# A change to a kernel

A Trainium2 kernel in raw Bass. Each change is traced through the code before it is run; then its result is given, and at the end why.

## The inputs

From the reference program:

~~~python
kernel_name = 'mk_macaron_d1_jaxref_r8_722041'
_drawn_inputs = setup_inputs
def setup_inputs(seed: int=0):
    np.random.seed(seed)
    _w = jnp.asarray
    def _L0_attn_setup():
        import jax, jax.numpy as jnp
        import numpy as np
        import math
        B, T, C = (4, 256, 128)
        H, DQK, DV = (16, 64, 64)
        key = jax.random.key(seed)
        k1, k2, k3, k4, k5 = jax.random.split(key, 5)
        x_q = jax.random.normal(k1, (B, T, C), dtype=jnp.float32)
        w_q = jax.random.normal(k2, (H, DQK, C), dtype=jnp.float32) / math.sqrt(C)
        w_k = jax.random.normal(k3, (H, DQK, C), dtype=jnp.float32) / math.sqrt(C)
        w_v = jax.random.normal(k4, (H, DV, C), dtype=jnp.float32) / math.sqrt(C)
        w_o = jax.random.normal(k5, (DV * H, C), dtype=jnp.float32) / math.sqrt(C)
        return {'x_q': x_q, 'w_q': w_q, 'w_k': w_k, 'w_v': w_v, 'w_o': w_o}
    _L0_attn_in = _L0_attn_setup()
    def _L0_ffn_setup():
        import jax, jax.numpy as jnp
        import numpy as np
        DIM = 128
        def _reference_tuple_inner(x, W_r, W_k, W_v, mu_r, mu_k):
            B, T, C = x.shape
            x_prev = jnp.concatenate([jnp.zeros((B, 1, C), x.dtype), x[:, :-1, :]], axis=1)
            xr = mu_r * x + (1.0 - mu_r) * x_prev
            xk = mu_k * x + (1.0 - mu_k) * x_prev
            r = jax.nn.sigmoid(jnp.einsum('btc,dc->btd', xr, W_r))
            k = jnp.einsum('btc,dc->btd', xk, W_k)
            k_act = jnp.square(jax.nn.relu(k))
            out = r * jnp.einsum('btc,dc->btd', k_act, W_v)
            new_state = x[:, -1, :]
            return (out, new_state)
        key = jax.random.key(seed)
        ks = jax.random.split(key, 6)
        B, T, C = (8, 256, DIM)
        x = jax.random.normal(ks[0], (B, T, C), dtype=jnp.float32)
        s = 1.0 / np.sqrt(C)
        W_r = jax.random.uniform(ks[1], (C, C), jnp.float32, -s, s)
        W_k = jax.random.uniform(ks[2], (C, C), jnp.float32, -s, s)
        W_v = jax.random.uniform(ks[3], (C, C), jnp.float32, -s, s)
        mu_r = jax.random.uniform(ks[4], (C,), jnp.float32)
        mu_k = jax.random.uniform(ks[5], (C,), jnp.float32)
        return {'x': x, 'W_r': W_r, 'W_k': W_k, 'W_v': W_v, 'mu_r': mu_r, 'mu_k': mu_k}
    _L0_ffn_in = _L0_ffn_setup()
    _d = {'L0_attn_x_q': _L0_attn_in['x_q'], 'L0_attn_w_q': _L0_attn_in['w_q'], 'L0_attn_w_k': _L0_attn_in['w_k'], 'L0_attn_w_v': _L0_attn_in['w_v'], 'L0_attn_w_o': _L0_attn_in['w_o'], 'L0_ffn_W_r': _L0_ffn_in['W_r'], 'L0_ffn_W_k': _L0_ffn_in['W_k'], 'L0_ffn_W_v': _L0_ffn_in['W_v'], 'L0_ffn_mu_r': _L0_ffn_in['mu_r'], 'L0_ffn_mu_k': _L0_ffn_in['mu_k']}
    _x0 = _d['L0_attn_x_q']
    _d['L0_attn_x_q'] = jax.random.normal(jax.random.fold_in(jax.random.key(seed), 1), (1, 2048, 128), dtype=_x0.dtype)
    del _x0
    return _d
def setup_inputs(seed=0):
    import zlib
    import numpy as np
    out = dict(_drawn_inputs(seed))
    spreads = {}
    factors = {'L0_ffn_W_r': 3.316, 'L0_ffn_mu_r': 6.571}
    for name, (base, spread) in spreads.items():
        noise = np.random.default_rng([zlib.crc32(name.encode()), seed]).standard_normal(out[name].shape)
        drawn = base * np.exp(spread * noise) if base else spread * noise
        out[name] = jnp.asarray(drawn.astype(out[name].dtype))
    for name, factor in factors.items():
        out[name] = (out[name] * factor).astype(out[name].dtype)
    return out
~~~

## The kernel

This version passes the check below. Parts that the changes do not touch are left out, as marked.

~~~python
import numpy as np
import concourse.bass as bass
from concourse import mybir
from contextlib import ExitStack
C = 128
T = 2048
H = 16
D = 64
PAIRS = H // 2
CH = 512
NC = T // CH
TB = 128
BPC = CH // TB
NT = T // TB
# ... lines 15 to 17 left out
UNITS = [(c, j, max(0, j - BPC * c) * TB) for c in range(NC) for j in range(BPC * (c + 1))]
NU = len(UNITS)
LAST = [UNITS.index((c, BPC * (c + 1) - 1, CH - TB)) for c in range(NC)]
PIECES = [(c, b, a, k) for c in range(NC) for b in range(BPC) for a in range(2) for k in range(c + 1)]
NM = len(PIECES)
LEAD = 42
NP = 4
ST_RING = 3
PROJ, MROW, SUMS, OUTP, RECIP, NORM = "proj", "mrow", "sums", "outp", "recip", "norm"
SIDE = {1: (SUMS, -1, 3, 0), 4: (MROW, 0, 2, 0), 5: (PROJ, 1, 0, 0), 7: (PROJ, 1, 0, 1),
        8: (OUTP, -1, 3, 0), 9: (SUMS, 0, 0, 0), 10: (PROJ, 1, 0, 2), 11: (PROJ, 1, 1, 0),
        13: (PROJ, 1, 1, 1), 14: (PROJ, 1, 1, 2), 15: (OUTP, 0, 0, 0), 16: (SUMS, 0, 1, 0),
        17: (PROJ, 1, 2, 0), 19: (PROJ, 1, 2, 1), 20: (MROW, 0, 3, 0), 21: (PROJ, 1, 2, 2),
        22: (OUTP, 0, 1, 0), 24: (MROW, 1, 0, 0), 25: (SUMS, 0, 2, 0), 31: (OUTP, 0, 2, 0),
        32: (MROW, 1, 1, 0), 33: (PROJ, 1, 3, 0), 35: (PROJ, 1, 3, 1), 36: (PROJ, 1, 3, 2)}
# ... lines 33 to 41 stand in the diff
    def ahead(self, k):
        return Pair(self.n + k, self.i, self.eng, self.bases)
    def parity(self):
        return self.n % 2
    def count(self, sem, per_pair, index, each=1):
        fixed = (per_pair * self.n + index + 1) * each
        if self.i is None:
            return fixed
        if sem.name not in self.bases:
            self.bases[sem.name] = self.eng.snap(self.i * (2 * per_pair * each))
        return self.bases[sem.name] + fixed
def wait(eng, sem, pair, per_pair, index, each=1):
    n = pair.count(sem, per_pair, index, each)
    if not (isinstance(n, int) and n <= 0):
        eng.wait_ge(sem, n)
# ... lines 57 to 63 left out
def macaron_kernel(nc, x_t, w_qkv, w_o, w_r, w_k, w_v, mu_r, mu_k, out_t):
# ... lines 65 to 67 left out
    with ctx:
        def sb(name, shape, dt=f32):
            return ctx.enter_context(nc.sbuf_tensor(name, shape, dt))
        def sem(name):
            return ctx.enter_context(nc.semaphore(name))
        x = sb("x", [C, T])
        xh = sb("xh", [C, T], f32r)
        xl = sb("xl", [C, T], f32r)
        keys1 = sb("keys1", [128, 2, NC, 2, CH], f32r)
# ... lines 77 to 83 stand in the diff
        part = sb("part", [128, 2, 2, CH])
        yn = sb("yn", [128, CH])
        lrow = sb("lrow", [128, CH])
        rcol = sb("rcol", [128, 8])
        icol = sb("icol", [128, 8])
        irow = sb("irow", [1, 2 * CH])
        yraw = sb("yraw", [128, CH])
        rb = sb("rb", [128, CH])
        w_raw = sb("w_raw", [C, 3 * 128])
        wh = sb("wh", [C, 3 * 128], f32r)
        wl = sb("wl", [C, 3 * 128], f32r)
        wo = sb("wo", [128, 2, C])
# ... lines 96 to 106 stand in the diff
        mean_w = sb("mean_w", [128, 128])
        eps = sb("eps", [128, 1])
        gate = sb("gate", [128, NU])
        wf = sb("wf", [C, 3, C])
        mu = sb("mu", [C, 2])
# ... lines 112 to 141 stand in the diff
        def slot_of(u):
            return u % NP
        def st_bank(tile):
            return tile % ST_RING
        @block.sync
        def _(sp):
            for c in range(NC):
                sp.dma_start(x[:, chunk(c)], x_t[:, chunk(c)]).then_inc(d_in[c], 16)
            sp.dma_start(wf[:, 0, :], w_r).then_inc(d_c, 16)
            sp.dma_start(wf[:, 1, :], w_k).then_inc(d_c, 16)
            sp.dma_start(wf[:, 2, :], w_v).then_inc(d_c, 16)
# ... lines 153 to 177 left out
            def spread(p, c):
                wait(sp, s_lr, p, NC, c)
                wait(sp, s_rc, p, NC, c - 1)
                for a in range(2):
                    sp.dma_start(rcol[D * a:D * a + D, :], lrow[D * a:D * a + 1, :]
                                 .rearrange("o (r t) -> o r t", t=8)).then_inc(d_l, 16)
                wait(sp, s_rc, p, NC, c)
                wait(sp, d_b, p, NC, c - 1, 32)
                sp.dma_start(irow[:, :].rearrange("o (r t) -> o r t", t=8), icol[:, :]).then_inc(d_i, 16)
                wait(sp, d_i, p, NC, c, 16)
                wait(sp, s_yn, p, NC, c - 1)
                for a in range(2):
                    sp.dma_start(rb[D * a:D * a + D, :], irow[0:1, a * CH:(a + 1) * CH]
                                 .unsqueeze(1).to_broadcast([1, D, CH])).then_inc(d_b, 16)
            zero = Pair(0)
# ... lines 193 to 198 left out
            def body(p):
                more = p.i is not None or p.n < PAIRS - 1
# ... lines 201 to 221 left out
                    operands(nxt, 2)
                    row_max(nxt, 0)
                spread(p, 2)
                if more:
# ... lines 226 to 287 stand in the diff
                    kind, p, c, k = tasks.pop()
                    if kind == PROJ:
                        if k < 2:
                            wait(pe, s_lo, p, 8, 2 * c + k)
# ... lines 292 to 302 stand in the diff
                        for n, (w, xx) in enumerate(((wh, xh), (wl, xh), (wh, xl))):
                            mm = pe.matmul(misc[:, :], w[:, k * 128:(k + 1) * 128], xx[:, chunk(c)],
                                           start=n == 0, stop=n == 2)
                    else:
                        for b in range(BPC):
                            t = BPC * c + b
                            for n, (w, xx) in enumerate(((wh, xh), (wl, xh), (wh, xl))):
                                mm = pe.matmul(misc[:, b * TB:(b + 1) * TB], xx[:, t * TB:(t + 1) * TB],
                                               w[:, 256:384], start=n == 0, stop=n == 2)
                    mm.then_inc(s_pj, 1)
# ... lines 313 to 315 left out
                elif kind == SUMS:
                    wait(pe, s_ac, p, NU, LAST[c])
                    wait(pe, s_pa, p, NU, LAST[c])
                    for a in range(2):
                        mm = pe.matmul(misc[D * a:D * a + D, :], ones[:, :], part[:, c % 2, a, :],
# ... lines 321 to 327 left out
            def piece(p, g):
# ... lines 329 to 336 left out
                mm = pe.matmul(bank[:, 0:width], qry1[:, c, a, b * TB:(b + 1) * TB],
                               keys1[:, p.parity(), k, a, 0:width], start=True, stop=k < c)
                if k == c:
                    mm = pe.matmul(bank[:, width - TB:width], identb[:, :], above[:, :],
# ... lines 341 to 354 left out
            def weighted(p, u):
# ... lines 356 to 359 left out
                wait(pe, s_ex, p, 2 * NU, 2 * u + 1)
                if j >= BPC * c:
                    wait(pe, s_mk, p, NT, BPC * c + j % BPC)
                for a in range(2):
                    mm = pe.matmul(ps[D * a:D * a + D, 3 + c % 2, off:CH],
                                   vals[:, p.parity() * NT + j, D * a:D * a + D],
                                   prob[:, slot_of(u), a, off:CH],
# ... lines 367 to 382 stand in the diff
                    g = 2 * u + LEAD
                    ahead, g = (p, g) if g < NM else (p.ahead(1), g - NM)
                    lead = ahead is p or more
                    scores(p, u, 0)
# ... lines 387 to 391 left out
                    elif p.n > 0:
                        weighted(p.ahead(-1), NU - 1)
                    if lead:
                        piece(ahead, g + 1)
                    if u in SIDE:
# ... lines 397 to 402 stand in the diff
                    tasks.append((kind, p.ahead(k), c, n))
            over_pairs(nc, pe, body)
            last = Pair(PAIRS - 1)
# ... lines 406 to 460 stand in the diff
                act.activation(wh[:, :], w_raw[:, :], ACT.Copy).then_inc(s_wh, 1)
            def task(kind, p, c, k):
                if kind == PROJ:
                    wait(act, s_pj, p, 12, 3 * c + k)
                    if k < 2:
                        if k == 0:
                            if c >= 2:
                                wait(act, d_a[c - 2], p, 1, 0, 192)
                            else:
                                wait(act, d_a[c + 2], p.ahead(-1), 1, 0, 192)
                        act.activation(high[:, c % 2, k, :], misc[:, :], ACT.Copy).then_inc(s_hv, 1)
                    else:
                        wait(act, s_pv, p.ahead(-2), NU, NU - 1)
                        v0 = p.parity() * NT + BPC * c
                        act.activation(vals[:, v0:v0 + BPC, :].rearrange("p b c -> p (b c)"), misc[:, :],
                                       ACT.Copy).then_inc(s_hv, 1)
                elif kind == MROW:
                    wait(act, s_mt, p, NC, c)
                    wait(act, d_m, p, NC, c - 1, 16)
                    act.activation(mrow[:, :], misc[0:8, 0:128], ACT.Copy).then_inc(s_mr, 1)
                elif kind == SUMS:
                    wait(act, s_sum, p, NC, c)
                    wait(act, d_l, p, NC, c - 1, 32)
                    act.activation(lrow[:, :], misc[:, :], ACT.Copy).then_inc(s_lr, 1)
                    wait(act, s_pv, p, NU, LAST[c])
# ... lines 486 to 495 stand in the diff
                    c, j, off = UNITS[u]
                    wait(act, s_pv, p, NU, u - NP)
                    wait(act, s_ac, p, NU, u - NP)
                    wait(act, s_pa, p, NU, u - NP)
                    for a in range(2):
                        wait(act, s_st, p, 2 * NU, 2 * u + a)
                        act.activation(prob[:, slot_of(u), a, off:CH], ps[:, st_bank(2 * u + a), off:CH],
                                       ACT.Exp, scale=SCALE).then_inc(s_ex, 1)
                    if u in SIDE:
                        kind, k, cc, n = SIDE[u]
                        if (k < 1 or more) and not (k < 0 and p.n == 0):
# ... lines 507 to 580 stand in the diff
                dve.tensor_tensor(wl[:, :], w_raw[:, :], wh[:, :].bitcast(f32), ALU.subtract)\
                    .then_inc(s_wl, 1)
            def task(kind, p, c, k):
                if kind == PROJ and k < 2:
                    wait(dve, s_hv, p, 12, 3 * c + k)
                    if k == 0:
                        if c >= 2:
                            wait(dve, d_a[c - 2], p, 1, 0, 192)
                        else:
                            wait(dve, d_a[c + 2], p.ahead(-1), 1, 0, 192)
                    dve.tensor_tensor(low[:, c % 2, k, :], misc[:, :], high[:, c % 2, k, :].bitcast(f32),
                                      ALU.subtract).then_inc(s_lo, 1)
                elif kind == RECIP:
                    wait(dve, d_l, p, NC, c, 32)
                    wait(dve, d_i, p, NC, c - 1, 16)
                    dve.reciprocal(icol[:, :], rcol[:, :]).then_inc(s_rc, 1)
                elif kind == NORM:
                    wait(dve, d_b, p, NC, c, 32)
                    wait(dve, s_yr, p, NC, c)
                    wait(dve, s_op, p, NC, c - 1)
                    dve.tensor_tensor(yn[:, :], yraw[:, :], rb[:, :], ALU.mult).then_inc(s_yn, 1)
                elif kind == OUTP:
                    wait(dve, s_op, p, NC, c)
                    wait(dve, s_xa, p, NC, c - NC)
                    dve.tensor_tensor(x[:, chunk(c)], x[:, chunk(c)], misc[:, :], ALU.add).then_inc(s_xa, 1)
# ... lines 606 to 611 left out
            def maxima(p, c):
                wait(dve, s_rd, p, NM, max(g for g in range(NM) if PIECES[g][0] == c))
                wait(dve, s_mt, p, NC, c - 2)
                dve.tensor_reduce(neg[:, c % 2, :], most[:, c % 2, :, 0:c + 1], AX.X, ALU.max,
                                  negate=True).then_inc(s_nm, 1)
            def sums(p, u):
# ... lines 618 to 624 left out
                if j == 1:
                    wait(dve, s_sum, p, NC, c - 2)
                    if off:
                        dve.tensor_copy(part[:, c % 2, :, 0:off], prob[:, s0, :, 0:off])
                    dve.tensor_tensor(part[:, c % 2, :, off:POOL_FROM], prob[:, s0, :, off:POOL_FROM],
                                      prob[:, s, :, off:POOL_FROM], ALU.add).then_inc(s_ac, 2)
                else:
                    wait(dve, s_ac, p, NU, u - 1)
                    dve.tensor_tensor(part[:, c % 2, :, off:POOL_FROM], part[:, c % 2, :, off:POOL_FROM],
                                      prob[:, s, :, off:POOL_FROM], ALU.add)\
# ... lines 635 to 649 stand in the diff
                        kind, k, c, n = steps[u]
                        if (k < 1 or more) and not (k < 0 and p.n == 0):
                            task(kind, p.ahead(k), c, n)
                if u in MAXIMA:
                    k, c = MAXIMA[u]
                    if k < 1 or more:
# ... lines 656 to 661 stand in the diff
                    g = 2 * u + LEAD
                    ahead, g = (p, g) if g < NM else (p.ahead(1), g - NM)
                    lead = ahead is p or more
                    if lead:
# ... lines 666 to 668 left out
                        sums(p, u - 1)
                    if lead:
                        piece(ahead, g + 1)
                sums(p, NU - 1)
# ... lines 673 to 683 stand in the diff
            pool.memset(above[:, :], 0.0).then_inc(s_pool, 1)
            pool.memset(ones[:, :], 1.0).then_inc(s_set, 1)
            pool.memset(mean_w[:, :], 1.0 / C).then_inc(s_set, 1)
            pool.memset(eps[:, :], EPS).then_inc(s_set, 1)
            pool.wait_ge(s_pool, 2)
            pool.wait_ge(s_set, 1)
            pool.affine_select(out=ident[:, :], in_=ident[:, :], compare_op=ALU.not_equal, fill=1.0,
                               base=0, pattern=[[-1, 128]], channel_multiplier=1).then_inc(s_set, 1)
            pool.affine_select(out=above[:, :], in_=above[:, :], compare_op=ALU.is_ge, fill=-1e30,
                               base=0, pattern=[[-1, 128]], channel_multiplier=1).then_inc(s_set, 1)
# ... lines 694 to 746 left out
~~~

## The check

Each version is built for the chip and then run in the instruction-level simulator with its race detector on. The run must end, and the outputs must be finite and agree with the reference within bounds. A version can fail by a data race, a semaphore race, a deadlock, NaN or inf, wrong values, a read of memory that it has not written, or a refusal by the build. The simulator fills memory that was never written with NaN and refuses most reads of bytes that still belong to an earlier tile.

## Change 1, to the kernel above

~~~diff
--- before.py
+++ after.py
@@ -33,9 +33,41 @@
 DVE_SIDE = {3: (RECIP, -1, 3, 0), 7: (NORM, -1, 3, 0), 11: (RECIP, 0, 0, 0), 14: (NORM, 0, 0, 0),
             18: (RECIP, 0, 1, 0), 21: (NORM, 0, 1, 0), 27: (RECIP, 0, 2, 0), 30: (NORM, 0, 2, 0)}
 SLOTS = sorted(SIDE)
-BEFORE = ([(PROJ, 0, c, k) for c in range(2) for k in range(3)] + [("max", 0, 8)] + [(MROW, 0, 0, 0)]
-          + [(PROJ, 0, 2, k) for k in range(3)] + [("max", 8, 24)] + [(MROW, 0, 1, 0)]
-          + [(PROJ, 0, 3, k) for k in range(3)] + [("max", 24, LEAD)])
+PE_START = [("mean", 0), ("mean", 1), ("mean", 2), ("mean", 3), ("var", 0), ("var", 1), ("spread", 0),
+            ("var", 2), ("spread", 1), ("var", 3), ("spread", 2), ("spread", 3), ("mixed", 0),
+            ("mixed", 1), ("value", 0), ("mixed", 2), ("value", 1), ("mean", 4), ("mixed", 3),
+            ("value", 2), ("mean", 5), ("var", 4), ("value", 3), ("var", 5), ("spread", 4),
+            ("mean", 6), ("spread", 5), ("var", 6), ("mean", 7), ("proj", 0, 0), ("spread", 6),
+            ("var", 7), ("proj", 0, 1), ("spread", 7), ("proj", 0, 2), ("proj", 1, 0), ("proj", 1, 1),
+            ("proj", 1, 2), ("proj", 2, 0), ("max", 0, 4), ("proj", 2, 1), ("max", 4, 8),
+            ("proj", 2, 2), ("mrow", 0), ("max", 8, 12), ("proj", 3, 0), ("max", 12, 16),
+            ("proj", 3, 1), ("max", 16, 24), ("proj", 3, 2), ("mrow", 1), ("max", 24, LEAD)]
+ACT_START = [("square", 0), ("square", 1), ("square", 2), ("square", 3), ("deviation", 0),
+             ("deviation", 1), ("deviation", 2), ("previous", 0), ("deviation", 3), ("previous", 1),
+             ("weights",), ("nonlinear", 0), ("previous", 2), ("nonlinear", 1), ("previous", 3),
+             ("nonlinear", 2), ("square", 4), ("nonlinear", 3), ("square", 5), ("deviation", 4),
+             ("deviation", 5), ("high", 0), ("square", 6), ("high", 1), ("deviation", 6),
+             ("square", 7), ("proj", 0, 0), ("deviation", 7), ("high", 2), ("proj", 0, 1),
+             ("high", 3), ("proj", 0, 2), ("proj", 1, 0), ("proj", 1, 1), ("proj", 1, 2),
+             ("proj", 2, 0), ("proj", 2, 1), ("proj", 2, 2), ("mrow", 0), ("proj", 3, 0),
+             ("proj", 3, 1), ("proj", 3, 2), ("mrow", 1)]
+DVE_START = [("center", 0), ("center", 1), ("center", 2), ("center", 3), ("inverse", 0),
+             ("inverse", 1), ("scale", 0), ("inverse", 2), ("scale", 1), ("mix", 0), ("inverse", 3),
+             ("scale", 2), ("mix", 1), ("scale", 3), ("weights",), ("mix", 2), ("update", 0),
+             ("mix", 3), ("update", 1), ("center", 4), ("update", 2), ("center", 5), ("inverse", 4),
+             ("update", 3), ("inverse", 5), ("scale", 4), ("center", 6), ("low", 0), ("scale", 5),
+             ("inverse", 6), ("center", 7), ("low", 1), ("proj", 0, 0), ("scale", 6),
+             ("inverse", 7), ("low", 2), ("proj", 0, 1), ("scale", 7), ("low", 3), ("proj", 1, 0),
+             ("proj", 1, 1), ("proj", 2, 0), ("max", 0, 4), ("proj", 2, 1), ("max", 4, 8),
+             ("neg", 0), ("max", 8, 12), ("proj", 3, 0), ("max", 12, 16), ("proj", 3, 1),
+             ("max", 16, 24), ("neg", 1), ("max", 24, LEAD)]
+END_FIRST = {0: 19, 1: 25, 2: 32}
+PE_END = {0: ("mean",), 1: ("var",), 2: ("spread",), 4: ("mixed",), 5: ("value",)}
+ACT_END = {1: ("deviation",), 4: ("gate",)}
+DVE_END = {0: ("center", "square"), 1: ("inverse",), 2: ("scale", "previous", "mix"),
+           4: ("relu2",), 5: ("update",)}
+def end_steps(steps, u):
+    return [(name, c) for c, u0 in END_FIRST.items() for name in steps.get(u - u0, ())]
 class Pair:
     def __init__(self, n, i=None, eng=None, bases=None):
         self.n, self.i, self.eng, self.bases = n, i, eng, bases
@@ -77,7 +109,8 @@
         keys2 = sb("keys2", [65, 2, NC, 2, CH], f32r)
         qry1 = sb("qry1", [128, NC, 2, CH], f32r)
         qry2 = sb("qry2", [65, NC, 2, CH], f32r)
-        vals = sb("vals", [128, 2 * NT, C])
+        vz = sb("vz", [128, 1 + 2 * NT * C])
+        vals = vz[:, 1:].rearrange("p (s c) -> p s c", c=C)
         high = sb("high", [128, 2, 2, CH], f32r)
         low = sb("low", [128, 2, 2, CH], f32r)
         prob = sb("prob", [128, NP, 2, CH])
@@ -96,11 +129,8 @@
         most = sb("most", [128, 2, 8, NC])
         neg = sb("neg", [128, 2, 8])
         mrow = sb("mrow", [8, 128], f32r)
-        rinv = sb("rinv", [128, 16])
-        rinvh = sb("rinvh", [128, 16], f32r)
-        rinvl = sb("rinvl", [128, 16], f32r)
+        rinv = sb("rinv", [128, 3 * NT])
         ident = sb("ident", [128, 128])
-        identr = sb("identr", [128, 128], f32r)
         identb = sb("identb", [128, 128], bf16)
         above = sb("above", [128, 128], bf16)
         ones = sb("ones", [128, D])
@@ -112,30 +142,50 @@
         omu = sb("omu", [C, 2])
         pflat = prob[:, :, :, :].rearrange("p s a t -> p (s a t)")
         aflat = part[:, :, :, :].rearrange("p s a t -> p (s a t)")
-        vflat = vals[:, :, :].rearrange("p s c -> p (s c)")
-        xc, sq = pflat[:, 0:T], pflat[:, T:2 * T]
-        xn = vflat[:, T - 1:2 * T]
+        hflat = high[:, :, :, :].rearrange("p s a t -> p (s a t)").bitcast(f32)
+        lflat = low[:, :, :, :].rearrange("p s a t -> p (s a t)").bitcast(f32)
+        xn = vz[:, 0:1 + T]
+        def piece_of(flat, n):
+            return flat[:, n * CH:(n + 1) * CH]
+        def xc(i):
+            return piece_of(pflat, i % NC) if i < 2 * NC else piece_of(hflat, 0)
+        def sq(i):
+            return piece_of(pflat, 4 + i % 2) if i < 2 * NC else piece_of(hflat, 1)
+        def mixed(i, n):
+            if i >= NC:
+                return piece_of(hflat, 2 + n)
+            return piece_of(pflat, 6 + n) if i % 2 == 0 else (lrow, yraw)[n][:, :]
+        def gate_of(i):
+            return piece_of(aflat, i % 2) if i < NC else piece_of(lflat, 0)
+        def act_of(i):
+            return piece_of(aflat, 2 + i % 2) if i < NC else piece_of(lflat, 1)
+        def gated(i):
+            return yn[:, :] if i < NC else piece_of(lflat, 2)
         ps = ctx.enter_context(nc.psum_tensor("ps", [128, 8, CH], f32))
         misc = ps[:, 7, :]
+        def norm_bank(i):
+            return i % NC if i < 2 * NC else 5
+        def mix_bank(i, n):
+            return 4 + n if i < NC else 6 - n
         s_set = sem("s_set")
         d_x, d_c, d_w, d_wo, d_m, d_out = (sem(n) for n in ("d_x", "d_c", "d_w", "d_wo", "d_m", "d_out"))
         d_in = [sem(f"d_in{c}") for c in range(NC)]
         d_a = [sem(f"d_a{c}") for c in range(NC)]
         l_mean, l_xc, l_sq, l_var, l_std, l_rs, l_sp, l_xn = (
             sem(n) for n in ("l_mean", "l_xc", "l_sq", "l_var", "l_std", "l_rs", "l_sp", "l_xn"))
-        l_hi, l_lo, l_t = sem("l_hi"), sem("l_lo"), sem("l_t")
-        f_t, f_mix, f_z, f_r, f_ka, f_v, f_x, f_k = (
-            sem(n) for n in ("f_t", "f_mix", "f_z", "f_r", "f_ka", "f_v", "f_x", "f_k"))
+        l_hi, l_lo = sem("l_hi"), sem("l_lo")
+        f_t, f_mix, f_z, f_r, f_ka, f_v, f_g, f_x, f_k = (
+            sem(n) for n in ("f_t", "f_mix", "f_z", "f_r", "f_ka", "f_v", "f_g", "f_x", "f_k"))
         s_omu = sem("s_omu")
         s_st, s_mx, s_pv, s_pj, s_mt, s_sum, s_op = (
             sem(n) for n in ("s_st", "s_mx", "s_pv", "s_pj", "s_mt", "s_sum", "s_op"))
         s_ex, s_hv, s_mr, s_lr, s_yr, s_wh = (
             sem(n) for n in ("s_ex", "s_hv", "s_mr", "s_lr", "s_yr", "s_wh"))
         d_l, d_i, d_b = (sem(n) for n in ("d_l", "d_i", "d_b"))
-        s_rd, s_nm, s_ac, s_lo, s_rc, s_yn, s_xa, s_wl, s_ri = (
-            sem(n) for n in ("s_rd", "s_nm", "s_ac", "s_lo", "s_rc", "s_yn", "s_xa", "s_wl", "s_ri"))
+        s_rd, s_nm, s_ac, s_lo, s_rc, s_yn, s_xa, s_wl = (
+            sem(n) for n in ("s_rd", "s_nm", "s_ac", "s_lo", "s_rc", "s_yn", "s_xa", "s_wl"))
         s_mk, s_pa = sem("s_mk"), sem("s_pa")
-        l_t2, l_t3, s_pool = (sem(n) for n in ("l_t2", "l_t3", "s_pool"))
+        s_pool = sem("s_pool")
         block = ctx.enter_context(nc.Block())
         def chunk(c):
             return slice(c * CH, (c + 1) * CH)
@@ -226,62 +276,57 @@
                     row_max(nxt, 1)
                     operands(nxt, 3)
             over_pairs(nc, sp, body)
-            spread(Pair(PAIRS - 1), NC - 1)
             for c in range(NC):
                 sp.wait_ge(f_x, NC + c + 1)
                 sp.dma_start(out_t[:, chunk(c)], x[:, chunk(c)]).then_inc(d_out, 16)
             sp.wait_ge(d_out, 16 * NC)
         @block.tensor
         def _(pe):
-            def norm(k):
-                for c in range(NC):
-                    if k == 0:
+            def normal(step, i):
+                c = i % NC
+                if step == "mean":
+                    if i < NC:
                         pe.wait_ge(d_in[c], 16)
-                    elif k == 1:
-                        pe.wait_ge(f_x, c + 1)
+                    elif i < 2 * NC:
+                        pe.wait_ge(f_x, i - NC + 1)
                     else:
                         pe.wait_ge(s_xa, NC * (PAIRS - 1) + c + 1)
-                    pe.matmul(ps[:, c, :], mean_w[:, :], x[:, chunk(c)], start=True, stop=True)\
-                        .then_inc(l_mean, 1)
-                for c in range(NC):
-                    pe.wait_ge(l_sq, NC * k + c + 1)
+                        if i == 2 * NC:
+                            pe.wait_ge(s_rd, NM * PAIRS)
+                        else:
+                            pe.wait_ge(f_x, i - NC)
+                    pe.matmul(ps[:, norm_bank(i), :], mean_w[:, :], x[:, chunk(c)],
+                              start=True, stop=True).then_inc(l_mean, 1)
+                elif step == "var":
+                    pe.wait_ge(l_sq, i + 1)
                     for b in range(BPC):
-                        t = BPC * c + b
-                        mm = pe.matmul(ps[:, 4, t:t + 1], sq[:, t * TB:(t + 1) * TB], mean_w[:, 0:1],
+                        mm = pe.matmul(ps[:, norm_bank(i), b:b + 1], sq(i)[:, b * TB:(b + 1) * TB],
+                                       mean_w[:, 0:1], start=True, stop=True)
+                    mm.then_inc(l_var, 1)
+                else:
+                    pe.wait_ge(l_rs, i + 1)
+                    for b in range(BPC):
+                        t = BPC * i + b
+                        mm = pe.matmul(ps[:, norm_bank(i), b * TB:(b + 1) * TB],
+                                       rinv[:, t:t + 1].to_broadcast([128, 128]), ident[:, :],
                                        start=True, stop=True)
-                    mm.then_inc(l_var, 1)
-                pe.wait_ge(l_rs, k + 1)
-                for c in range(NC):
-                    for b in range(BPC):
-                        t = BPC * c + b
-                        for n, part_ in enumerate((rinvh, rinvl)):
-                            mm = pe.matmul(ps[:, c, b * TB:(b + 1) * TB],
-                                           part_[:, t:t + 1].to_broadcast([128, 128]), identr[:, :],
-                                           start=n == 0, stop=n == 1)
                     mm.then_inc(l_sp, 1)
-            def feed_forward(k):
-                def values(c):
-                    pe.wait_ge(f_ka, NC * k + c + 1)
-                    pe.matmul(ps[:, c, :], wf[:, 2, :], aflat[:, (2 + c % 2) * CH:(3 + c % 2) * CH],
-                              start=True, stop=True).then_inc(f_v, 1)
-                for c in range(NC):
-                    s = c % 2
-                    base = (1 - s) * T
+            def feed_forward(step, i):
+                if step == "mixed":
                     for n in range(2):
-                        pe.wait_ge(f_mix, 2 * (NC * k + c) + n + 1)
-                        if c >= 2:
-                            pe.wait_ge((f_r, f_k)[n], NC * k + c - 1)
-                        pe.matmul(ps[:, 4 + 2 * n + s, :], wf[:, n, :],
-                                  pflat[:, base + (2 + n) * CH:base + (3 + n) * CH],
+                        pe.wait_ge(f_mix, 2 * i + n + 1)
+                        if 0 < i < NC:
+                            pe.wait_ge((f_r, f_k)[n], i)
+                        pe.matmul(ps[:, mix_bank(i, n), :], wf[:, n, :], mixed(i, n),
                                   start=True, stop=True).then_inc(f_z, 1)
-                    if c:
-                        values(c - 1)
-                values(NC - 1)
-            pe.wait_ge(s_set, 5)
-            pe.wait_ge(d_c, 48)
-            norm(0)
-            feed_forward(0)
-            norm(1)
+                else:
+                    pe.wait_ge(f_ka, i + 1)
+                    if i >= NC:
+                        pe.wait_ge(f_r, i + 1)
+                    elif i:
+                        pe.wait_ge(f_g, i)
+                    pe.matmul(ps[:, 6, :], wf[:, 2, :], act_of(i), start=True, stop=True)\
+                        .then_inc(f_v, 1)
             tasks = []
             def bank_free():
                 if tasks:
@@ -292,11 +337,16 @@
                         else:
                             wait(pe, s_hv, p, 12, 3 * c + 2)
                     else:
-                        wait(pe, {MROW: s_mr, SUMS: s_lr, OUTP: s_xa}[kind], p, NC, c)
+                        if kind == SUMS and p.n == PAIRS - 1 and c == NC - 1:
+                            kind = RECIP
+                        wait(pe, {MROW: s_mr, SUMS: s_lr, RECIP: s_rc, OUTP: s_xa}[kind], p, NC, c)
             def task(kind, p, c, k):
                 bank_free()
                 tasks.append((kind, p, c, k))
                 if kind == PROJ:
+                    if p.i is None and p.n == 0 and k == 0:
+                        pe.wait_ge(l_hi, c + 1)
+                        pe.wait_ge(l_lo, c + 1)
                     if c == 0 and k == 0:
                         wait(pe, s_wl, p, 1, 0)
                     if k < 2:
@@ -367,16 +417,29 @@
                                    start=j == 0, stop=u == LAST[c])
                 mm.then_inc(s_pv, 1)
             zero = Pair(0)
-            pe.wait_ge(s_set, 6)
-            for c in range(NC):
-                pe.wait_ge(l_lo, c + 1)
-            pe.wait_ge(l_hi, NC)
-            for what, *rest in BEFORE:
-                if what == "max":
+            pe.wait_ge(s_set, 5)
+            for what, *rest in PE_START:
+                if what in ("mean", "var", "spread"):
+                    normal(what, rest[0])
+                elif what in ("mixed", "value"):
+                    if rest[0] == 0 and what == "mixed":
+                        pe.wait_ge(d_c, 48)
+                    feed_forward(what, rest[0])
+                elif what == "max":
+                    if rest[0] == 0:
+                        pe.wait_ge(f_x, NC)
                     for g in range(*rest):
                         piece(zero, g)
-                else:
-                    task(what, zero, rest[1], rest[2])
+                elif what == "proj":
+                    task(PROJ, zero, *rest)
+                else:
+                    task(MROW, zero, rest[0], 0)
+            pe.wait_ge(s_set, 6)
+            def end_step(step, c):
+                if step in ("mixed", "value"):
+                    feed_forward(step, NC + c)
+                else:
+                    normal(step, 2 * NC + c)
             def body(p):
                 more = p.i is not None or p.n < PAIRS - 1
                 for u in range(NU):
@@ -397,6 +460,9 @@
                         kind, k, c, n = SIDE[u]
                         if (k < 1 or more) and not (k < 0 and p.n == 0):
                             task(kind, p.ahead(k), c, n)
+                    if not more:
+                        for step, c in end_steps(PE_END, u):
+                            end_step(step, c)
                 if more:
                     tasks.clear()
                     kind, k, c, n = SIDE[SLOTS[-1]]
@@ -406,55 +472,50 @@
             weighted(last, NU - 1)
             for kind in (SUMS, OUTP):
                 task(kind, last, NC - 1, 0)
-            norm(2)
-            feed_forward(1)
+            for steps in PE_END.values():
+                for step in steps:
+                    end_step(step, NC - 1)
         @block.scalar
         def _(act):
-            def norm(k):
-                for c in range(NC):
-                    act.wait_ge(l_xc, NC * k + c + 1)
-                    act.activation(sq[:, chunk(c)], xc[:, chunk(c)], ACT.Square).then_inc(l_sq, 1)
-                act.wait_ge(l_var, NC * (k + 1))
-                act.activation(rinv[:, :], ps[:, 4, 0:NT], ACT.Sqrt, bias=eps[:, 0:1]).then_inc(l_std, 1)
-            def feed_forward(k):
-                def nonlinear(c):
-                    s = c % 2
-                    act.wait_ge(f_z, 2 * (NC * k + c) + 1)
-                    if c >= 2:
-                        act.wait_ge(f_x, NC * k + c - 1)
-                    act.activation(aflat[:, s * CH:(s + 1) * CH], ps[:, 4 + s, :], ACT.Sigmoid)\
+            def step(what, i):
+                c = i % NC
+                if what == "square":
+                    act.wait_ge(l_xc, i + 1)
+                    if i >= 2:
+                        act.wait_ge(l_var, i - 1)
+                    act.activation(sq(i), xc(i), ACT.Square).then_inc(l_sq, 1)
+                elif what == "deviation":
+                    act.wait_ge(l_var, i + 1)
+                    act.activation(rinv[:, BPC * i:BPC * (i + 1)], ps[:, norm_bank(i), 0:BPC], ACT.Sqrt,
+                                   bias=eps[:, 0:1]).then_inc(l_std, 1)
+                elif what == "high":
+                    act.wait_ge(l_xn, NC + i + 1)
+                    act.activation(xh[:, chunk(c)], xn[:, 1 + c * CH:1 + (c + 1) * CH], ACT.Copy)\
+                        .then_inc(l_hi, 1)
+                elif what == "previous":
+                    act.wait_ge(s_omu, 1)
+                    act.wait_ge(l_xn, i + 1)
+                    if i >= 2:
+                        act.wait_ge(f_z, 2 * (i - 1))
+                    for n in range(2):
+                        act.activation(mixed(i, n), xn[:, c * CH:(c + 1) * CH], ACT.Copy,
+                                       scale=omu[:, n:n + 1]).then_inc(f_t, 1)
+                elif what == "gate":
+                    act.wait_ge(f_z, 2 * i + 1)
+                    if i >= 2:
+                        act.wait_ge(f_x, i - 1 if i < NC else i)
+                    act.activation(gate_of(i), ps[:, mix_bank(i, 0), :], ACT.Tanh, scale=0.5)\
                         .then_inc(f_r, 1)
-                    act.wait_ge(f_z, 2 * (NC * k + c) + 2)
-                    if c >= 2:
-                        act.wait_ge(f_v, NC * k + c - 1)
-                    if NC * k + c:
-                        act.wait_ge(f_ka, NC * k + c)
-                    act.activation(rb[:, :], ps[:, 6 + s, :], ACT.Relu).then_inc(f_k, 1)
-                    act.wait_ge(f_k, NC * k + c + 1)
-                    act.activation(aflat[:, (2 + s) * CH:(3 + s) * CH], rb[:, :], ACT.Square)\
-                        .then_inc(f_ka, 1)
-                for c in range(NC):
-                    base = (1 - c % 2) * T
-                    act.wait_ge(l_xn, NC * (2 * k) + (c + 1 if c == 0 else NC))
-                    if c >= 2:
-                        act.wait_ge(f_mix, 2 * (NC * k + c - 1))
-                        act.wait_ge(f_z, 2 * (NC * k + c - 1))
-                    for n in range(2):
-                        act.activation(pflat[:, base + n * CH:base + (n + 1) * CH],
-                                       xn[:, c * CH:(c + 1) * CH], ACT.Copy, scale=omu[:, n:n + 1])\
-                            .then_inc(f_t, 1)
-                    if c:
-                        nonlinear(c - 1)
-                nonlinear(NC - 1)
-            act.wait_ge(s_set, 5)
-            act.wait_ge(s_omu, 1)
-            norm(0)
-            feed_forward(0)
-            norm(1)
-            for c in range(NC):
-                act.wait_ge(l_xn, NC + c + 1)
-                act.activation(xh[:, chunk(c)], xn[:, 1 + c * CH:1 + (c + 1) * CH], ACT.Copy)\
-                    .then_inc(l_hi, 1)
+                else:
+                    step("gate", i)
+                    act.wait_ge(f_z, 2 * i + 2)
+                    if i >= 2:
+                        act.wait_ge(f_v, i - 1)
+                    if i:
+                        act.wait_ge(f_ka, i)
+                    act.activation(rb[:, :], ps[:, mix_bank(i, 1), :], ACT.Relu).then_inc(f_k, 1)
+                    act.wait_ge(f_k, i + 1)
+                    act.activation(act_of(i), rb[:, :], ACT.Square).then_inc(f_ka, 1)
             def split_weights(p):
                 wait(act, d_w, p, 1, 0, 16)
                 wait(act, s_pj, p.ahead(-1), 12, 11)
@@ -486,10 +547,16 @@
                     wait(act, s_yn, p, NC, c - 1)
                     act.activation(yraw[:, :], ps[:, 3 + c % 2, :], ACT.Copy).then_inc(s_yr, 1)
             zero = Pair(0)
-            split_weights(zero)
-            for what, *rest in BEFORE:
-                if what != "max":
-                    task(what, zero, rest[1], rest[2])
+            act.wait_ge(s_set, 5)
+            for what, *rest in ACT_START:
+                if what == "weights":
+                    split_weights(zero)
+                elif what == "proj":
+                    task(PROJ, zero, *rest)
+                elif what == "mrow":
+                    task(MROW, zero, rest[0], 0)
+                else:
+                    step(what, rest[0])
             def body(p):
                 more = p.i is not None or p.n < PAIRS - 1
                 for u in range(NU):
@@ -507,74 +574,71 @@
                             task(kind, p.ahead(k), cc, n)
                     if u == 4 and more:
                         split_weights(p.ahead(1))
+                    if not more:
+                        for what, c in end_steps(ACT_END, u):
+                            step(what, (NC if what == "gate" else 2 * NC) + c)
             over_pairs(nc, act, body)
-            task(SUMS, Pair(PAIRS - 1), NC - 1, 0)
-            norm(2)
-            feed_forward(1)
+            step("deviation", 3 * NC - 1)
+            step("gate", 2 * NC - 1)
         @block.vector
         def _(dve):
-            def norm(k):
-                for c in range(NC):
-                    if k == 1:
-                        dve.wait_ge(f_x, c + 1)
-                    if k == 2:
-                        dve.wait_ge(s_xa, NC * (PAIRS - 1) + c + 1)
-                    dve.wait_ge(l_mean, NC * k + c + 1)
-                    dve.tensor_tensor(xc[:, chunk(c)], x[:, chunk(c)], ps[:, c, :], ALU.subtract)\
+            def step(what, i):
+                c = i % NC
+                if what == "center":
+                    if i >= NC:
+                        if i < 2 * NC:
+                            dve.wait_ge(f_x, i - NC + 1)
+                        else:
+                            dve.wait_ge(s_xa, NC * (PAIRS - 1) + c + 1)
+                    dve.wait_ge(l_mean, i + 1)
+                    dve.tensor_tensor(xc(i), x[:, chunk(c)], ps[:, norm_bank(i), :], ALU.subtract)\
                         .then_inc(l_xc, 1)
-                dve.wait_ge(l_std, k + 1)
-                dve.reciprocal(rinv[:, :], rinv[:, :]).then_inc(s_ri, 1)
-                reciprocals[0] += 1
-                dve.wait_ge(s_ri, reciprocals[0])
-                dve.tensor_copy(rinvh[:, :], rinv[:, :]).then_inc(l_t, 1)
-                dve.wait_ge(l_t, k + 1)
-                dve.tensor_tensor(rinvl[:, :], rinv[:, :], rinvh[:, :].bitcast(f32), ALU.subtract)\
-                    .then_inc(l_rs, 1)
-                for c in range(NC):
-                    dve.wait_ge(l_xc, NC * k + c + 1)
-                    dve.wait_ge(l_sp, NC * k + c + 1)
-                    dve.tensor_tensor(xn[:, 1 + c * CH:1 + (c + 1) * CH], xc[:, chunk(c)], ps[:, c, :],
-                                      ALU.mult).then_inc(l_xn, 1)
-            reciprocals = [0]
-            def feed_forward(k):
-                def update(c):
-                    s = c % 2
-                    dve.wait_ge(f_v, NC * k + c + 1)
-                    dve.wait_ge(f_r, NC * k + c + 1)
-                    if NC * k + c:
-                        dve.wait_ge(f_x, NC * k + c)
-                    dve.tensor_tensor(yn[:, :], ps[:, c, :], aflat[:, s * CH:(s + 1) * CH], ALU.mult)\
-                        .then_inc(l_t2, 1)
-                    dve.wait_ge(l_t2, NC * k + c + 1)
-                    dve.scalar_tensor_tensor(x[:, chunk(c)], yn[:, :], 0.5, x[:, chunk(c)], ALU.mult,
+                elif what == "square":
+                    dve.wait_ge(l_xc, i + 1)
+                    dve.tensor_tensor(sq(i), xc(i), xc(i), ALU.mult).then_inc(l_sq, 1)
+                elif what == "inverse":
+                    dve.wait_ge(l_std, i + 1)
+                    dve.reciprocal(rinv[:, BPC * i:BPC * (i + 1)], rinv[:, BPC * i:BPC * (i + 1)])\
+                        .then_inc(l_rs, 1)
+                elif what == "scale":
+                    dve.wait_ge(l_xc, i + 1)
+                    dve.wait_ge(l_sp, i + 1)
+                    if NC <= i < 2 * NC - 1:
+                        dve.wait_ge(f_t, 2 * (i - NC) + 4)
+                    dve.tensor_tensor(xn[:, 1 + c * CH:1 + (c + 1) * CH], xc(i),
+                                      ps[:, norm_bank(i), :], ALU.mult).then_inc(l_xn, 1)
+                elif what == "low":
+                    dve.wait_ge(l_hi, i + 1)
+                    dve.tensor_tensor(xl[:, chunk(c)], xn[:, 1 + c * CH:1 + (c + 1) * CH],
+                                      xh[:, chunk(c)].bitcast(f32), ALU.subtract).then_inc(l_lo, 1)
+                elif what == "previous":
+                    dve.wait_ge(l_xn, 2 * NC + c + 1)
+                    for n in range(2):
+                        dve.tensor_scalar(mixed(i, n), xn[:, c * CH:(c + 1) * CH], omu[:, n:n + 1],
+                                          None, ALU.mult).then_inc(f_t, 1)
+                elif what == "mix":
+                    for n in range(2):
+                        dve.wait_ge(f_t, 2 * i + n + 1)
+                        dve.scalar_tensor_tensor(mixed(i, n), xn[:, 1 + c * CH:1 + (c + 1) * CH],
+                                                 mu[:, n:n + 1], mixed(i, n), ALU.mult, ALU.add)\
+                            .then_inc(f_mix, 1)
+                elif what == "relu2":
+                    dve.wait_ge(f_z, 2 * i + 2)
+                    dve.tensor_scalar(piece_of(lflat, 3), ps[:, mix_bank(i, 1), :], 0.0, None, ALU.max)\
+                        .then_inc(f_k, 1)
+                    dve.wait_ge(f_k, i + 1)
+                    dve.tensor_tensor(act_of(i), piece_of(lflat, 3), ps[:, mix_bank(i, 1), :],
+                                      ALU.mult).then_inc(f_ka, 1)
+                else:
+                    dve.wait_ge(f_v, i + 1)
+                    dve.wait_ge(f_r, i + 1)
+                    if i:
+                        dve.wait_ge(f_x, i)
+                    dve.scalar_tensor_tensor(gated(i), gate_of(i), 1.0, ps[:, 6, :], ALU.add, ALU.mult)\
+                        .then_inc(f_g, 1)
+                    dve.wait_ge(f_g, i + 1)
+                    dve.scalar_tensor_tensor(x[:, chunk(c)], gated(i), 0.25, x[:, chunk(c)], ALU.mult,
                                              ALU.add).then_inc(f_x, 1)
-                for c in range(NC):
-                    base = (1 - c % 2) * T
-                    if c >= 2:
-                        dve.wait_ge(f_z, 2 * (NC * k + c - 1))
-                    dve.wait_ge(l_xn, NC * (2 * k) + c + 1)
-                    for n in range(2):
-                        dve.wait_ge(f_t, 2 * (NC * k + c) + n + 1)
-                        dve.scalar_tensor_tensor(pflat[:, base + (2 + n) * CH:base + (3 + n) * CH],
-                                                 xn[:, 1 + c * CH:1 + (c + 1) * CH], mu[:, n:n + 1],
-                                                 pflat[:, base + n * CH:base + (n + 1) * CH],
-                                                 ALU.mult, ALU.add).then_inc(f_mix, 1)
-                    if c:
-                        update(c - 1)
-                update(NC - 1)
-            dve.wait_ge(s_set, 5)
-            dve.tensor_copy(identr[:, :], ident[:, :])
-            dve.tensor_copy(identb[:, :], ident[:, :])
-            dve.memset(vflat[:, T - 1:T], 0.0)
-            dve.wait_ge(d_x, 32)
-            dve.tensor_scalar(omu[:, :], mu[:, :], -1.0, 1.0, ALU.mult, ALU.add).then_inc(s_omu, 1)
-            norm(0)
-            feed_forward(0)
-            norm(1)
-            for c in range(NC):
-                dve.wait_ge(l_hi, c + 1)
-                dve.tensor_tensor(xl[:, chunk(c)], xn[:, 1 + c * CH:1 + (c + 1) * CH],
-                                  xh[:, chunk(c)].bitcast(f32), ALU.subtract).then_inc(l_lo, 1)
             def split_weights(p):
                 wait(dve, s_wh, p, 1, 0)
                 wait(dve, s_pj, p.ahead(-1), 12, 11)
@@ -635,15 +699,28 @@
                         .then_inc(s_ac, 2 if u == LAST[c] - 1 else 1)
             MAXIMA = {3: (0, 2), 19: (0, 3), 23: (1, 0), 31: (1, 1)}
             zero = Pair(0)
-            split_weights(zero)
-            for what, *rest in BEFORE:
-                if what == "max":
+            dve.memset(vz[:, 0:1], 0.0)
+            dve.wait_ge(s_set, 5)
+            dve.tensor_copy(identb[:, :], ident[:, :])
+            for what, *rest in DVE_START:
+                if what == "weights":
+                    split_weights(zero)
+                elif what == "max":
                     for g in range(*rest):
                         piece(zero, g)
-                    if rest[1] < LEAD:
-                        maxima(zero, 0 if rest[1] == 8 else 1)
-                else:
-                    task(what, zero, rest[1], rest[2])
+                elif what == "neg":
+                    maxima(zero, rest[0])
+                elif what == "proj":
+                    task(PROJ, zero, *rest)
+                else:
+                    step(what, rest[0])
+                if (what, rest) == ("center", [NC - 1]):
+                    dve.wait_ge(d_x, 32)
+                    dve.tensor_scalar(omu[:, :], mu[:, :], -1.0, 1.0, ALU.mult, ALU.add)\
+                        .then_inc(s_omu, 1)
+            def end_step(what, c):
+                norm = what in ("center", "square", "inverse", "scale")
+                step(what, (2 * NC if norm else NC) + c)
             def side(p, u, more):
                 for steps in (SIDE, DVE_SIDE):
                     if u in steps:
@@ -656,6 +733,9 @@
                         maxima(p.ahead(k), c)
                 if u == 4 and more:
                     split_weights(p.ahead(1))
+                if not more:
+                    for what, c in end_steps(DVE_END, u):
+                        end_step(what, c)
             def body(p):
                 more = p.i is not None or p.n < PAIRS - 1
                 for u in range(NU):
@@ -673,11 +753,17 @@
                 side(p, NU - 1, more)
             over_pairs(nc, dve, body)
             last = Pair(PAIRS - 1)
-            for kind in (RECIP, NORM, OUTP):
-                task(kind, last, NC - 1, 0)
-            dve.memset(vflat[:, T - 1:T], 0.0).then_inc(l_t3, 1)
-            norm(2)
-            feed_forward(1)
+            c = NC - 1
+            wait(dve, s_sum, last, NC, c)
+            dve.reciprocal(rb[:, :], misc[:, :]).then_inc(s_rc, 1)
+            wait(dve, s_rc, last, NC, c)
+            wait(dve, s_pv, last, NU, NU - 1)
+            wait(dve, s_op, last, NC, c - 1)
+            dve.tensor_tensor(yn[:, :], ps[:, 3 + c % 2, :], rb[:, :], ALU.mult).then_inc(s_yn, 1)
+            task(OUTP, last, c, 0)
+            for steps in DVE_END.values():
+                for what in steps:
+                    end_step(what, c)
         @block.gpsimd
         def _(pool):
             pool.memset(ident[:, :], 0.0).then_inc(s_pool, 1)
~~~

### Trace

1. Hunks, in diff order.
 - Tables `PE_START`, `ACT_START`, `DVE_START`, `PE_END`, `ACT_END`, `DVE_END` and `END_FIRST` replace `BEFORE`.
 - `vals` becomes a view of `vz` from column 1.
 - `rinv` grows to 48 columns; `rinvh`, `rinvl` and `identr` go.
 - `xc`, `sq`, `mixed`, `gate_of`, `act_of` and `gated` place temporaries in `prob`, `part`, `high`, `low`, `lrow`, `yraw` and `yn`; `norm_bank` and `mix_bank` pick banks of `ps`.
 - `f_g` is added; `l_t`, `l_t2`, `l_t3` and `s_ri` go.
 - SP loses the last `spread`.
 - PE: per-chunk `normal` and `feed_forward`, `RECIP` in `bank_free`, `l_hi`/`l_lo` waits in PROJ, and `s_set` 6 moved later.
 - ACT: `step`, Tanh gate, no last SUMS.
 - DVE: `step`, end steps in `side`, direct reciprocal of `misc` for the last chunk.

2. Space and shape. `vz` adds 4 bytes per partition, `rinv` adds 128, and the removals exceed that. `xn = vz[:, 0:2049]`, so chunk c at `1 + c*CH` is exactly `vals` slots 4c..4c+3, parity 0. `rinv` index 4i+4 reaches 48 at i=11, in bounds.

3. Does pair 0's value projection overwrite live `xn`? ACT writes `vals` slots 4c.. after `s_pj`, and PE's PROJ with k=0 waits `l_hi >= c+1` and `l_lo >= c+1`. Both later readers of chunk c have finished. The `previous` readers finished before `update`. Closed. At the end pair 7 uses parity 1; pair 6's last read is `weighted(p.ahead(-1), NU - 1)` at u=0 of pair 7, before `s_xa` of that pair.

4. Column 0: DVE's `memset(vz[:, 0:1])` is first on its queue, ACT reads it after `l_xn >= 1`, and nothing writes it again because `vals` starts at column 1. It still holds zero for the second feed-forward.

5. Start order, norm 0. PE runs mean 0-3, var 0, var 1, spread 0. ACT square 2 needs `l_var` 1 and square 3 needs 2; both come before spread 0. Spread 0 needs `l_rs` 1, from inverse 0, from deviation 0, which follows square 3. Deviation 2 needs var 2, after spread 0; DVE needs it only after scale 0. Inverse 3 follows mix 0, which needs `previous` 0 (`l_xn` 1, `s_omu`), ahead of deviation 3 on ACT. No cycle.

6. Feed-forward at the start. mix 2 needs `f_t` 6 from `previous` 2, after nonlinear 0, which needs `f_z` 2 from mixed 0. PE mixed 2 needs `f_r`/`f_k` 2 from nonlinear 1, after `previous` 2. value 1 needs `f_g` 1, from update 0, whose `f_v` 1 was issued before mixed 2. value 3 needs `f_g` 3: update 2 precedes center 5 and inverse 4 on DVE. No cycle.

7. Norm 1 mixed with projections. Inverse 6 needs deviation 6, after high 1 (`l_xn` 6, from scale 5, which precedes inverse 6). PE proj(0,0) follows mean 7 and needs low 0, already issued; proj(0,1) needs `s_lo` 1, ahead of which DVE needs only low 1. High 3 needs scale 7, whose spread 7 follows proj(0,1). These complete.

8. PE then runs proj(2,0), max 0-3, proj(2,1), max 4-7, proj(2,2), mrow 0. DVE has proj(2,0), max, proj(2,1), max, neg 0 in step. `d_a[0]` needs only chunk 0's projections. The initial SP operand calls are left out; pieces 8-23 use only chunks 0 and 1, so row maxima before later operands would still be servable.

9. Does moving `s_set` 6 past the pieces expose `above` or `identb`? Printed Pool increments give ones 1, mean_w 2, eps 3, ident 4, above 5; PE waits 5 first. `identb` is copied by DVE before any update, and PE waits `f_x >= NC` at the first piece. The sixth increment's target is left out; PE takes it before the scores.

10. Start-phase banks and buffers. Banks 0-3 serve norms 0 and 1: mean 4 waits `f_x` 1, after scale 0. mixed i waits for ACT's reads of banks 4 and 5. `sq(i)` is rewritten after `l_var >= i-1`; `mixed(i)` after `f_z >= 2(i-1)`; `act_of` after `f_v >= i-1`; `gate_of` after `f_x >= i-1`. Scale 4 overwriting `xn` waits `f_t` 4, which covers `previous` 1's read of column 512; scale 7 needs only `f_t` 8, already waited by mix 3.

11. End phase. NM=80 and LEAD=42, so pair 7's last pieces fall at u=18; mean 8 at u=19 waits `s_rd` 640 before taking bank 5. Bank 5 then passes mean, center, var, deviation, spread, scale, mixed n=1, relu2; mean 9 waits `f_x` 5. Bank 6 passes mixed n=0, gate, then value after `f_r >= 5`. Those two engines never hold the same bank unordered.

12. `high` and `low` reused at the end: pair 7 projects nothing ahead because `more` is false, and its operand DMAs feed pieces completed before `s_rd` 640. `hflat` 1 is rewritten by DVE square 9 after inverse 8, hence after var 8's read. `hflat` 2-3 are rewritten after relu2 waited `f_z`; `lflat` 1 after update waited `f_v`.

13. End deadlock trial, chunk 0: 19 mean/center/square, 20 var/deviation/inverse, 21 spread/scale/mix, 23 mixed/gate/relu2, 24 value/update. PE mean 9 at u=25 needs update 4 at DVE step 24, whose sums need exponentials already issued. Chunk 2's `s_xa` comes from OUTP at 31, before 32. No cycle.

14. Last normalisation. SUMS writes 64 equal rows per head, so `reciprocal(rb, misc)` gives each row's divisor. `bank_free` waits `s_rc` 32 for it; DVE waits `s_pv` 320 before reading bank 4, one PSUM input. `rb`'s last DMA write was seen through `d_b` by NORM. Nobody waits for the missing last `s_lr`.

15. Arithmetic. Sigmoid(z) = 0.5(tanh(z/2)+1), so 0.25·(tanh+1)·v equals the earlier 0.5·r·v. max(z,0)·z is relu squared. The fp32 spread against `ident` yields the reciprocal per column. Shared counters `l_sq`, `f_t`, `f_k`, `f_ka` pass from ACT's counts to DVE's only after ACT's are all consumed. The new operands are fp32 in legal memories: as the Trainium skill's PSUM page requires, no VectorE instruction has two PSUM tensors.

16. Forecast: a pass is expected. The riskiest access is the reuse of banks 5 and 6 during pair 7, closed by `pe.wait_ge(s_rd, NM * PAIRS)` and `pe.wait_ge(f_x, i - NC)`. Remaining doubt lies in the left-out SP and Pool lines.

Verdict before the run: it passes the check (chance of passing: 83 in 100).

### Result

The version passed the check.

## Why change 1 passed

A near version was refused by the build:

~~~text
AssertionError: scalar_tensor_tensor: in0 and in1 cannot both be in PSUM; an instruction reads at most one non-scalar input from PSUM (copy one to SBUF first)
  line 746, in body: side(p, u - 1, more)
  line 736, in side: end_step(what, c)
  line 721, in end_step: step(what, (2 * NC if norm else NC) + c)
  line 627, in step: dve.scalar_tensor_tensor(act_of(i), ps[:, mix_bank(i, 1), :], 0.0,
~~~

From that version to this one:

~~~diff
--- before.py
+++ after.py
@@ -625,7 +625,9 @@
                 elif what == "relu2":
                     dve.wait_ge(f_z, 2 * i + 2)
-                    dve.scalar_tensor_tensor(act_of(i), ps[:, mix_bank(i, 1), :], 0.0,
-                                             ps[:, mix_bank(i, 1), :], ALU.max, ALU.mult)\
-                        .then_inc(f_ka, 1)
+                    dve.tensor_scalar(piece_of(lflat, 3), ps[:, mix_bank(i, 1), :], 0.0, None, ALU.max)\
+                        .then_inc(f_k, 1)
+                    dve.wait_ge(f_k, i + 1)
+                    dve.tensor_tensor(act_of(i), piece_of(lflat, 3), ps[:, mix_bank(i, 1), :],
+                                      ALU.mult).then_inc(f_ka, 1)
                 else:
                     dve.wait_ge(f_v, i + 1)
~~~

The place closest to failing is the new `relu2` step, which squares the rectified matmul result on VectorE. At the end of pair 7, `DVE_END` has `4: ("relu2",)`, and `step` reads bank `mix_bank(i, 1)`, which is bank 5 for `i >= NC`.

The near version gave one `scalar_tensor_tensor` the same PSUM slice as both tensor inputs, with `ALU.max` and `ALU.mult`. The build refused it: "in0 and in1 cannot both be in PSUM". Its stack runs through `side`, `end_step` and `step` to that instruction.

This version first writes `max(z, 0)` into `piece_of(lflat, 3)`, in SBUF. The `tensor_tensor` then takes that piece and the PSUM slice, so each instruction has one PSUM tensor input. `dve.wait_ge(f_k, i + 1)` orders the second read after the first write. `max(z, 0) * z` still equals the squared relu.

The deciding rule comes from the message. The PSUM page agrees: a VectorE instruction may take at most one tensor input from PSUM, and with two trn2 reads the second as zeros without an error. On a chip the near form would therefore likely zero `act_of(i)` (not run).

The reuse of bank 5 itself is held by `pe.wait_ge(s_rd, NM * PAIRS)`, 640, and by `pe.wait_ge(f_x, i - NC)`.

The trace in hindsight. The forecast was right. Step 15 decided it: it cites the limit of one PSUM tensor input and finds no instruction that breaks it. Step 16, however, ranks the bank reuse as riskiest, not this operand.

Step 7 is false in "ahead of which DVE needs only low 1". In `DVE_START`, `("inverse", 6)` and `("center", 7)` also stand before `("proj", 0, 0)`; center 7 needs `l_mean` 8. This is harmless, as mean 7 precedes that projection in `PE_START`.

Recounted and right: 80 pieces, 40 units, `s_rd` 640, `s_pv` 320 and 48 `rinv` columns.

Steps 8 and 9 rested partly on left-out SP and Pool lines. The pass settles the step 16 doubt for the simulator, not for a chip.

To carry over. When an elementwise step on a matmul result moves to VectorE and uses that result twice, count the tensor inputs each instruction takes from PSUM, and check the wait between the two instructions if it is split.
